# A change to a kernel

A Trainium2 kernel in raw Bass. Each change is traced through the code before it is run; then its result is given, and at the end why.

## The inputs

From the reference program:

~~~python
kernel_name = 'mk_seq_postln_d2_jaxref_r4_d88a14'
~~~

The reference program's inputs, by name, type and shape:

~~~text
L0_attn_x: float32 [4, 2048, 256]
L0_attn_Wq: float32 [256, 256]
L0_attn_bq: float32 [256]
L0_attn_Wk: float32 [256, 256]
L0_attn_bk: float32 [256]
L0_attn_Wv: float32 [256, 256]
L0_attn_bv: float32 [256]
L0_attn_Wo: float32 [256, 256]
L0_attn_bo: float32 [256]
L0_attn_orf: float32 [64, 16]
L0_ffn_w_gate: float32 [704, 256]
L0_ffn_w_up: float32 [704, 256]
L0_ffn_w_down: float32 [256, 704]
L1_attn_wq: float32 [256, 256]
L1_attn_wk_a: float32 [64, 256]
L1_attn_wk_b: float32 [256, 64]
L1_attn_wv_a: float32 [64, 256]
L1_attn_wv_b: float32 [256, 64]
L1_attn_wo: float32 [256, 256]
L1_ffn_w_router: float32 [256, 8]
L1_ffn_wi: float32 [8, 256, 1024]
L1_ffn_wo: float32 [8, 1024, 256]
~~~

## The kernel

This version passes the check below. Parts that the changes do not touch are left out, as marked.

~~~python
from contextlib import ExitStack
import numpy as np
import concourse.bass as bass
from concourse import mybir
F32 = mybir.dt.float32
BF16 = mybir.dt.bfloat16
I32 = mybir.dt.int32
U32 = mybir.dt.uint32
ALU = mybir.AluOpType
ACT = mybir.ActivationFunctionType
AX = mybir.AxisListType.X
P = 128
NT = 64
D = 256
CH = 16
EPS_LN = 1e-5
MAGIC = 1.5 * 2.0 ** 22
SLOTS = 1280
CAP = 160
ORDER = "MVMSSMBSMS"
START = 20
RATE = ((1, 1), (1, 1))
LEAD = 20
W4 = (34, 34)
KRATE = 40
class Done:
    def __init__(self, sem=None, value=None):
        self.sem, self.value, self.needed = sem, value, False
class Queue:
    def __init__(self, sem):
        self.sem, self.items = sem, []
    def do(self, fn):
        d = Done(self.sem)
        self.items.append((fn, d))
        return d
    def wait(self, *dones):
        for d in dones:
            if d is not None:
                d.needed = True
                self.items.append((None, d))
    def number(self):
        n = 0
        for fn, d in self.items:
            if fn is not None and d.needed and d.sem is self.sem:
                n += 1
                d.value = n
    def emit(self, eng):
        seen = {}
        for fn, d in self.items:
            if fn is None:
                if seen.get(id(d.sem), 0) < d.value:
                    eng.wait_ge(d.sem, d.value)
                    seen[id(d.sem)] = d.value
            else:
                ins = fn(eng)
                if d.sem is not self.sem:
                    ins.then_inc(d.sem, 16)
                elif d.needed:
                    ins.then_inc(d.sem, 1)
class Dmas:
    def __init__(self, queue, sems):
        self.queue, self.sems, self.n, self.last = queue, sems, 0, [None] * len(sems)
    def start(self, fn):
        i = self.n % len(self.sems)
        self.n += 1
        v = 16
        if self.last[i] is not None:
            self.queue.wait(self.last[i])
            v = self.last[i].value + 16
        d = Done(self.sems[i], v)
        self.queue.items.append((fn, d))
        self.last[i] = d
        return d
    def drain(self):
        self.queue.wait(*self.last)
def build(nc, t):
    with ExitStack() as ctx:
        program(nc, t, ctx)
def program(nc, t, ctx):
    def sb(name, shape, dt=F32):
        return ctx.enter_context(nc.sbuf_tensor(name, shape, dt))
    def sem(name):
        return ctx.enter_context(nc.semaphore(name))
    def dram(name, shape, dt=F32):
        return nc.dram_tensor(name, shape, dt, kind="Internal").ap()
    PE, AC, VE, PO, SP = (Queue(sem(n)) for n in ("s_pe", "s_act", "s_dve", "s_pool", "s_sp"))
    dma = Dmas(SP, [sem(f"s_d{i}") for i in range(24)])
    pdma = Dmas(PO, [sem(f"s_g{i}") for i in range(16)])
    ps = ctx.enter_context(nc.psum_tensor("ps", [P, 4096], F32))
    bank = lambda i, n=1: ps[:, 512 * i:512 * (i + n)]
    ident = sb("identity", [P, P])
    stat = sb("stat", [P, 8, 4, 6])
    mv = sb("mv", [P, 8, 4, 2])
    vpe = sb("vpe", [P, 8, 4])
    rstd = sb("rstd", [P, 8, 4])
    nhalf = sb("nhalf", [P, 4])
    ARENA = 52200
    arena = sb("arena", [P, ARENA])
    X = arena[:, 0:NT * D].rearrange("p (a b) -> p a b", a=NT)
    L = sb("L", [P, 64, 8])[:, :, :]
    top = [NT * D]
    def take(shape, dt=F32):
        n = int(np.prod(shape[1:]))
        w = n if dt in (F32, I32, U32) else (n + 1) // 2
        w = (w + 7) // 8 * 8
        v = arena[:, top[0]:top[0] + w]
        top[0] += w
        assert top[0] <= ARENA, top[0]
        if dt != F32:
            v = v.bitcast(dt)
        v = v[:, 0:n]
        if len(shape) == 3:
            v = v.rearrange("p (a b) -> p a b", a=shape[1])
        elif len(shape) == 4:
            v = v.rearrange("p (a b c) -> p a b c", a=shape[1], b=shape[2])
        elif len(shape) == 5:
            v = v.rearrange("p (a b c d) -> p a b c d", a=shape[1], b=shape[2], c=shape[3])
        return v
    def load(dst, src):
        return dma.start(lambda e: e.dma_start(dst, src))
    def copy(q, dst, src):
        if q is AC:
            return AC.do(lambda e: e.activation(dst, src, ACT.Copy))
        return q.do(lambda e: e.tensor_copy(dst, src))
    def mm(out, a, b, start=True, stop=True, skip=False):
        return PE.do(lambda e: e.matmul(out, a, b, start=start, stop=stop, skip_group_check=skip))
    def tr(out, a, n=P):
        return PE.do(lambda e: e.transpose(out, a, ident[0:n, 0:n]))
    def tt(q, out, a, b, op):
        return q.do(lambda e: e.tensor_tensor(out, a, b, op))
    def ts(q, out, a, s1, s2, op0, op1=None):
        if op1 is None:
            return q.do(lambda e: e.tensor_scalar(out, a, s1, None, op0))
        return q.do(lambda e: e.tensor_scalar(out, a, s1, s2, op0, op1))
    def stt(out, a, s, b, op0, op1):
        return VE.do(lambda e: e.scalar_tensor_tensor(out=out, in0=a, scalar=s, in1=b, op0=op0, op1=op1))
    def red(out, a, op, **k):
        return VE.do(lambda e: e.tensor_reduce(out, a, AX, op, **k))
    def act(out, a, f, bias=0.0, scale=1.0):
        return AC.do(lambda e: e.activation(out, a, f, bias=bias, scale=scale))
# ... lines 141 to 144 left out
    def norm_stats(v, written):
# ... lines 146 to 156 left out
        PO.wait(a, ready["nhalf"])
        vp = ts(PO, vpe[:, i, :], mv[:, i, :, 1], EPS_LN, None, ALU.add)
        PO.wait(vp)
        r = tt(PO, rstd[:, i, :], vpe[:, i, :], nhalf[:, :], ALU.pow)
        return i, r
    def norm_apply(v, i, r, q=None):
        q = q or VE
        q.wait(r)
        d = []
        for j in range(4):
            dst = v[:, j, :]
            m, s = mv[:, i, j, 0:1], rstd[:, i, j:j + 1]
            d.append(q.do(lambda e, dst=dst, m=m, s=s: e.tensor_scalar(dst, dst, m, s, ALU.subtract, ALU.mult)))
        return d
    def quant(x, n, sc, rs, xn, c, done, split=True):
# ... lines 172 to 180 left out
        VE.wait(d)
        d = ts(VE, rs, rs, 1.0 - 2.0 ** -24, None, ALU.mult)
        VE.wait(d)
        d = tt(VE, blk(xn), blk(x), wide(rs), ALU.mult)
        VE.wait(d)
        d = ts(VE, c.bitcast(I32), xn.bitcast(I32), 0x7F800000, None, ALU.bitwise_and)
        VE.wait(d)
        d = ts(VE, c, c, 1.0, MAGIC, ALU.max, ALU.mult)
# ... lines 189 to 191 left out
        q.wait(d)
        d = tt(q, xn, xn, c, ALU.subtract)
        def rescale(q):
            q.wait(d)
            return tt(q, blk(xn), blk(xn), wide(sc), ALU.mult)
# ... lines 197 to 201 left out
    bfree = [[] for _ in range(8)]
# ... lines 203 to 208 left out
    def weights():
        zero = VE.do(lambda e: e.memset(W, 0.0))
        SP.wait(zero)
        for g in range(2):
            xz = xin[g].rearrange("(p a) d -> p (a d)", p=P)
            cleared.extend(load(xz[:, 1280 * i:1280 * i + 1280], W[:, 0:1280]) for i in range(2))
            cleared.append(load(eo[g][SLOTS:SLOTS + 1, :], W[0:1, 0:256]))
        last = q = None
        for name, dst in (("wg", wgT), ("wu", wuT), ("wd", wdT)):
            SP.wait(*(cleared if name == "wg" else [q]))
            if name == "wd":
                d = [load(W[:, 0:1408].rearrange("p (a b) -> p a b", a=2), t["wd"].rearrange("(a p) b -> p a b", p=P))]
# ... lines 221 to 244 left out
    WT = {n: take([P, 2, 256]) for n in "qkvo"}
# ... lines 246 to 269 left out
    def fetch(C, buf, free):
        SP.wait(*free)
        return load(buf.rearrange("p a b -> p (a b)"), t["xT"][C, :, :])
    wl, bl = {}, {}
# ... lines 274 to 279 left out
    z = VE.do(lambda e: e.memset(Wblk, 0.0))
    SP.wait(z)
    ol = [load(Wblk[16 * h:16 * h + 16, 64 * h:64 * h + 64], t["orfT"]) for h in range(8)]
    VE.wait(*ol)
    wb = ts(VE, Wblk, Wblk, 0.5, None, ALU.mult)
    va_free = [[VE.do(lambda e, v=v: e.memset(v, 1.0))] for v in va]
    for v in kvV + kvD:
# ... lines 287 to 295 left out
    def residual(C):
        x = load(X[:, 4 * C:4 * C + 4, :], t["x"][512 * C:512 * C + 512, :].rearrange("(a p) d -> p a d", p=P))
        PO.wait(x, bl["o"])
        v = X[:, 4 * C:4 * C + 4, :]
        xo[C] = tt(PO, v, v, bvo["o"].unsqueeze(1).to_broadcast([P, 4, D]), ALU.add)
# ... lines 301 to 305 left out
    kvd = {}
    final0 = [None] * CH
    def keys(b):
        pend = None
        def products(f, i, j, pd, vd, first):
            PE.wait(pd, vd)
            if first:
                PE.wait(*bfree[3])
            for G in range(4):
                for k in range(4):
                    h = 8 * (G // 2) + 2 * k + G % 2
                    d = mm(bank(3)[32 * k:32 * k + 32, 64 * G:64 * G + 64], va[i][:, j, h, :], phi[f][:, 64 * h:64 * h + 64],
                           first and G == 0, False, True)
            fr["phi"][f] = [d]
            return d
        for c in range(4):
            C = 4 * b + c
# ... lines 323 to 356 left out
            for j in range(4):
# ... lines 358 to 369 left out
                a = ts(PO, phi[f], phi[f], 1e-6, 0.125, ALU.add, ALU.mult)
                if pend:
                    dk = products(*pend)
                    if pend[2] == 3:
                        va_free[pend[1]] = [dk]
                pend = (f, i, j, a, vd, c == 0 and j == 0)
                yield
            fr["kT"][i] = [d]
            fr["ns"][i] = [a]
        dk = products(*pend)
        va_free[i] = [dk]
        AC.wait(dk, *fr["kvS"])
        a = copy(AC, kvS, bank(3)[:, 0:256])
        bfree[3] = [a]
        yield
        PE.wait(a, ready["ident"], *bfree[0])
        for ht in range(2):
            d = tr(bank(0)[:, P * ht:P * ht + P], kvS[:, P * ht:P * ht + P])
        fr["kvS"] = [d]
        V, Dn = kvV[b % 2], kvD[b % 2]
# ... lines 390 to 395 left out
        bfree[0] = [kvd[b]]
        yield
    def queries(b, chunks, way):
        V, Dn = kvV[b % 2], kvD[b % 2]
        q2, stk, m2, sr, rB, phq, f, (b4, b5, b7) = way
        stats = None
        for c in chunks:
            C = 4 * b + c
# ... lines 404 to 418 left out
            if stats:
                final0[last] = norm_apply(*stats)
                stats = None
            PE.wait(s, *cl, *bfree[b4])
            for ht in range(2):
# ... lines 424 to 427 left out
            VE.wait(a, *f["sr"])
            r = tt(VE, sr[0:96, :], bank(b4)[0:96, :], stk[0:96, :], ALU.subtract)
            bfree[b4] = [r]
            VE.wait(r)
            copy(VE, stk[32:64, :], sr[32:64, :])
            m = copy(VE, m2[64:96, :], sr[64:96, :])
            VE.wait(m)
            m = tt(VE, stk[64:96, :], sr[64:96, :], m2[64:96, :], ALU.subtract)
            f["sr"] = [m]
            yield
# ... lines 438 to 474 left out
            for g in range(2):
                bb = (b7, b4)[g]
                PE.wait(at, wl["o"], *bfree[bb])
                for j in range(2):
                    for k in range(2):
                        T = 2 * g + j
# ... lines 481 to 492 left out
    def together(*gens):
        gens = list(gens)
        while gens:
            for g in list(gens):
                if next(g, gens) is gens:
                    gens.remove(g)
    for C in range(8):
        residual(C)
    xqd = [fetch(0, xq_[0], []), fetch(1, xq_[1], [])]
    def woven(*streams):
        at = [0.0] * len(streams)
        while True:
            k = min(range(len(streams)), key=lambda n: at[n])
            at[k] += 1.0 / streams[k][1]
            if next(streams[k][0], streams) is streams and k == 0:
                return
    early_w = weights()
    woven((keys(0), 34), (early_w, W4[0]))
    for b in range(3):
        k = keys(b + 1)
        woven((queries(b, range(4), way0), 49), (k, KRATE), (early_w, W4[1]))
        for _ in k:
            pass
        if b == 0:
            for _ in early_w:
                pass
            SP.wait(ready["w4_turned"])
            for C in range(8, CH):
                residual(C)
    own = lambda: [kvd[3]]
    bf = phi[0].bitcast(BF16)
    way1 = (k2[0], bf[:, 0:512], bf[:, 512:1024], phi[1][:, 0:512], phi[1][:, 512:1024],
            [v.rearrange("p a b c -> p (a b c)").rearrange("p (a b) -> p a b", a=4) for v in va],
            {"q2": own(), "rB": own(), "stk": own(), "sr": own(), "phq": [own(), own()]}, (0, 1, 3))
    together(queries(3, (0, 2), way0), queries(3, (1, 3), way1))
    top[0] = mark0
    s0 = [PE.items[-1][1], final0[-2][-1], final0[-1][-1]]
    NB = 4
    xq = [take([P, 256]) for _ in range(NB)]
    xc = [take([P, 256]) for _ in range(NB)]
    xs = [[take([P, 16]) for _ in range(2)] for _ in range(NB)]
    xqT = [take([P, 2, P]) for _ in range(2)]
    sg = [take([P, 704]) for _ in range(2)]
    hh = [take([P, 704]) for _ in range(NB)]
    hn = [take([P, 704]) for _ in range(NB)]
    hc = [take([P, 704]) for _ in range(NB)]
    hs = [[take([P, 44]) for _ in range(2)] for _ in range(NB)]
    hT = [take([P, 6, P]) for _ in range(2)]
    for q in (AC, VE, PO, PE, SP):
        q.wait(*s0)
    xq_free, hn_free = [[] for _ in range(NB)], [[] for _ in range(NB)]
    xqT_free, hT_free = [[], []], [[], []]
    sg_free = [[], []]
    done1 = {}
    def quant_x(T):
        i = T % NB
        return quant(X[:, T, :], 256, xs[i][0], xs[i][1], xq[i], xc[i], final0[T // 4] + xq_free[i])(PO)
    def turn_x(T, xd):
        i, b = T % NB, T % 2
        PE.wait(xd, *bfree[7])
        for k in range(2):
            d = tr(bank(7)[:, 256 + k * P:256 + (k + 1) * P], xq[i][:, k * P:(k + 1) * P])
        xq_free[i] = [d]
        AC.wait(d, *xqT_free[b])
        a = copy(AC, xqT[b], bank(7)[:, 256:512].rearrange("p (a b) -> p a b", a=2))
        bfree[7] = [a]
        return a
    def up(T, a):
        i, b = T % NB, T % 2
        PE.wait(a, ready["w4"])
        for w, b0 in ((wgT, 0), (wuT, 2)):
            PE.wait(*bfree[b0], *bfree[b0 + 1])
            for k in range(2):
                for n in range(2):
                    d = mm(bank(b0 + n)[:, 0:352], xqT[b][:, k, :], w[:, k, n * 352:(n + 1) * 352], k == 0, k == 1)
            if b0 == 0:
                AC.wait(d, *sg_free[b])
                v = bank(0, 2).rearrange("p (a b) -> p a b", a=2)[:, :, 0:352]
                s = act(sg[b].rearrange("p (a b) -> p a b", a=2), v, ACT.Silu)
                bfree[0] = bfree[1] = [s]
        xqT_free[b] = [d]
        VE.wait(s, d, *hn_free[i])
        v = bank(2, 2).rearrange("p (a b) -> p a b", a=2)[:, :, 0:352]
        h = tt(VE, hh[i].rearrange("p (a b) -> p a b", a=2), v, sg[b].rearrange("p (a b) -> p a b", a=2), ALU.mult)
        bfree[2] = bfree[3] = [h]
        sg_free[b] = [h]
        return h
    def quant_h(T, hd):
        i = T % NB
        return quant(hh[i], 704, hs[i][0], hs[i][1], hn[i], hc[i], [hd])
    def turn_h(T, qd):
        i, b = T % NB, T % 2
        PE.wait(qd, *bfree[4], *bfree[5])
        for g in range(2):
            for k in range(3):
                kk = 3 * g + k
                n = 64 if kk == 5 else P
                d = PE.do(lambda e, g=g, k=k, kk=kk, n=n: e.transpose(bank(4 + g)[0:n, k * P:(k + 1) * P],
                                                                     hn[i][:, kk * P:kk * P + n], ident[:, :]))
            if g == 0:
                AC.wait(d, *hT_free[b])
                a = copy(AC, hT[b][:, 0:3, :].rearrange("p a b -> p (a b)"), bank(4)[:, 0:384])
                bfree[4] = [a]
            else:
                AC.wait(d)
                a1 = copy(AC, hT[b][:, 3:5, :].rearrange("p a b -> p (a b)"), bank(5)[:, 0:256])
                a2 = copy(AC, hT[b][0:64, 5, :], bank(5)[0:64, 256:384])
                bfree[5] = [a2]
        hn_free[i] = [d]
        return a, a1, a2
    def down(T, turned):
        b = T % 2
        PE.wait(*turned, *bfree[7])
        for k in range(6):
            n = 64 if k == 5 else P
            d = mm(bank(7)[:, 0:256], hT[b][0:n, k, :], wdT[0:n, k, :], k == 0, k == 5)
        hT_free[b] = [d]
        VE.wait(d)
        w = tt(VE, X[:, T, :], bank(7)[:, 0:256], X[:, T, :], ALU.add)
        bfree[7] = [w]
        return w
    final1 = []
    stored1 = []
    x1d = dram("x1d", (8192, D))
    x2d = dram("x2d", (8192, D))
    qd = dram("qd", (4, 6, 256, 2048), BF16)
    kd = dram("kd", (4, 6, 256, 2048), BF16)
    vdr = dram("vdr", (4, 16, 4, P, P))
    top1 = top[0]
    hi3 = top[0]
    wqR = take([P, 2, 256])
    wkaT = take([P, 2, P])
    wkR = take([P, 256])
    wvb = take([P, 256])
    wo1 = take([P, 2, 256])
    wr8 = take([P, 2, 8])
    sel = take([P, 68])
    eb = take([P, 4, 256])
    route_at = top[0]
    vst = [take([P, 16, 32]) for _ in range(2)]
    x2T = take([P, 2, 512])
    lat = take([P, 512])
    parts = take([P, 3, 2, 512], BF16)
    pres = take([P, 2, 512])
    stack_at = top[0]
    QM = take([P, 4, 2048], BF16)
    KM = take([P, 4, 2048], BF16)
    mxr = take([P, 16])
    mrow = take([P, 2, P], BF16)
    mres = take([P, P])
    mx4s = [take([P, 16, 4])]
    top[0] = 0
    QS = take([P, 8, 2048], BF16)
    KS = take([P, 8, 2048], BF16)
    VA = [take([P, 16, 128]) for _ in range(2)]
    Pb = [take([P, 512]) for _ in range(8)]
    at2s = [take([P, 16, 256]) for _ in range(2)]
    low3 = top[0]
    xc2 = take([P, 4, 256])
    Ob = take([P, 512])
    aT2 = take([P, 2, P])
    rT2 = take([P, 2, P])
    den = take([P, 16])
    mx4s.append(take([P, 16, 4]))
    assert top[0] <= top1, (top[0], top1)
    rot = eb[:, 0, :].rearrange("p (a b) -> p a b", a=2)
    wq1 = eb[:, 1:3, :]
    wkb = eb[:, 3, 0:128].rearrange("p (a b) -> p a b", a=2)
    l1 = [load(eb[:, 0, :], t["rot"]), load(wq1.rearrange("p a b -> p (a b)"), t["wq1"]),
          load(eb[:, 3, 0:128], t["wkb"])]
    l2 = [load(wkaT.rearrange("p a b -> p (a b)"), t["wkvaT"]), load(wvb[64:128, :], t["wvbT"]),
          load(wo1.rearrange("p a b -> p (a b)"), t["wo1T"]), load(sel, t["sel"]),
          load(wr8.rearrange("p a b -> p (a b)"), t["wr"])]
    PE.wait(*l1, *bfree[6])
    for k in range(2):
        for o in range(2):
            d = mm(bank(6)[:, 256 * k + P * o:256 * k + P * o + P], wq1[:, o, k * P:(k + 1) * P], rot[:, o, :])
    AC.wait(d)
    wq_d = copy(AC, wqR.rearrange("p a b -> p (a b)"), bank(6))
    PE.wait(wq_d)
    for o in range(2):
        dk_ = mm(bank(6)[0:64, P * o:P * o + P], wkb[:, o, :], rot[:, o, :])
    AC.wait(dk_)
    wk_d = copy(AC, wkR[0:64, :], bank(6)[0:64, 0:256])
    bfree[6] = [wk_d]
    vst_free = [[VE.do(lambda e, v=v: e.memset(v, 1.0))] for v in vst]
    PBF = [[] for _ in range(8)]
    slot_free = [[] for _ in range(8)]
    final2, stored2 = [], []
    VA_free = [[], []]
    mrow_free, Ob_free, at2_free = [], [], [[], []]
    nu = [0]
    pf = {"xc": [], "x2": [], "lat": [], "parts": [], "pres": [], "eb": [dk_, d], "aT": [], "rT": []}
    prepared = {}
    def prep(b, bks):
        st, n = [], 0
        def nb():
            nonlocal n
            n += 1
            bb = bks[n % len(bks)]
            PE.wait(*bfree[bb])
            return bb
        for c in range(4):
            C = 4 * b + c
            if b:
                xv = xc2
                SP.wait(*pf["xc"])
                xd = [load(xc2, x1d[512 * C:512 * C + 512, :].rearrange("(a p) d -> p a d", p=P))]
            else:
                xv = X[:, 4 * C:4 * C + 4, :]
                xd = final1[C]
            yield
            PE.wait(*xd)
            for k in range(2):
                bb = nb()
                for j in range(4):
                    d = tr(bank(bb)[:, j * P:(j + 1) * P], xv[:, j, k * P:(k + 1) * P])
                AC.wait(d, *pf["x2"])
                e = copy(AC, x2T[:, k, :], bank(bb))
                bfree[bb] = [e]
                yield
            if b:
                pf["xc"] = [d]
            PE.wait(e, *l2)
            bb = nb()
            for k in range(2):
                d = mm(bank(bb), wkaT[:, k, :], x2T[:, k, :], k == 0, k == 1)
            AC.wait(d, *pf["lat"])
            la = copy(AC, lat, bank(bb))
            bfree[bb] = [la]
            yield
            for w, dr in (("q", qd), ("k", kd)):
                PO.wait(*pf["parts"])
                rs = []
                for ht in range(2):
                    PE.wait(wq_d, wk_d)
                    bb = nb()
                    if w == "q":
                        for k in range(2):
                            d = mm(bank(bb), wqR[:, k, ht * P:(ht + 1) * P], x2T[:, k, :], k == 0, k == 1)
                        pf["x2"] = [d]
                    else:
                        PE.wait(la)
                        d = mm(bank(bb), wkR[0:64, ht * P:(ht + 1) * P], lat[0:64, :])
                    AC.wait(d, *pf["pres"])
                    a = copy(AC, pres[:, ht, :], bank(bb))
                    bfree[bb] = [a]
                    rs.append(a)
                    yield
                PO.wait(*rs)
                l = copy(PO, parts[:, 0, :, :], pres)
                PO.wait(l)
                l = tt(PO, pres, pres, parts[:, 0, :, :], ALU.subtract)
                PO.wait(l)
                l = copy(PO, parts[:, 1, :, :], pres)
                PO.wait(l)
                l = tt(PO, parts[:, 2, :, :], pres, parts[:, 1, :, :], ALU.subtract)
                pf["pres"] = [l]
                SP.wait(l)
                pf["parts"] = []
                for n_, i in enumerate((0, 1, 0, 1, 2, 0) if w == "q" else (0, 0, 1, 1, 0, 2)):
                    dst = dr[b, n_, :, 512 * c:512 * c + 512].rearrange("(a p) t -> p a t", p=P)
                    pf["parts"].append(load(dst, parts[:, i, :, :]))
                st += pf["parts"]
                yield
            for j in range(4):
                PE.wait(la)
                bb = nb()
                d = mm(bank(bb)[:, 0:256], lat[64:128, j * P:(j + 1) * P], wvb[64:128, :])
                AC.wait(d, *vst_free[j % 2])
                v = copy(AC, vst[j % 2][:, :, 0:16], bank(bb)[:, 0:256].rearrange("p (a b) -> p a b", a=16))
                bfree[bb] = [v]
                SP.wait(v)
                vst_free[j % 2] = [load(vdr[b, 4 * c + j].rearrange("g p c -> p g c"),
                                        vst[j % 2].rearrange("p (g a) b -> p g (a b)", g=4))]
                st += vst_free[j % 2]
                yield
            pf["lat"] = [d]
        prepared[b] = st
    groups = [(b, g) for b in range(4) for g in range(4)]
    def fetch_group(n):
        b, g = groups[n]
        SP.wait(*prepared[b])
        ld = []
        for i in range(4):
            h = 4 * g + i
            s = 4 * (n % 2) + i
            SP.wait(*slot_free[s])
            ld += [load(QS[0:96, s, :], qd[b, :, 16 * h:16 * h + 16, :]),
                   load(KS[0:96, s, :], kd[b, :, 16 * h:16 * h + 16, :])]
        SP.wait(*VA_free[n % 2])
        ld.append(load(VA[n % 2], vdr[b, :, g].rearrange("k p c -> p k c")))
        return ld
    def fetch_max(n, i, free):
        b, g = groups[n]
        h = 4 * g + i
        SP.wait(*prepared[b], *free)
        return [load(m[r:r + 64, i, :], dr[b, 0:4, 16 * h:16 * h + 16, :])
                for m, dr in ((QM, qd), (KM, kd)) for r in (0, 64)]
    rows = {}
    mtile = [0]
    mbanks = [6]
    def maxima():
        nonlocal mrow_free
        lds = [fetch_max(0, i, []) for i in range(4)]
        mx_free = [[], []]
        for n in range(16):
            for qc in range(4):
                mx4 = mx4s[qc % 2]
                for i in range(4):
                    PE.wait(*lds[i])
                    for q in range(4):
                        qt = 4 * qc + q
                        for kc in range(4):
                            bb = mbanks[mtile[0] % len(mbanks)]
                            mtile[0] += 1
                            r = slice(64 * (kc % 2), 64 * (kc % 2) + 64)
                            PE.wait(*bfree[bb])
                            d = mm(bank(bb), QM[r, i, qt * P:(qt + 1) * P], KM[r, i, kc * 512:(kc + 1) * 512])
                            if len(mbanks) == 1:
                                yield
                            VE.wait(d, *mx_free[qc % 2])
                            m = red(mx4[:, 4 * i + q, kc:kc + 1], bank(bb), ALU.max)
                            bfree[bb] = [m]
                            yield
                    if qc == 3 and n < 15:
                        while groups[n + 1][0] not in prepared:
                            background()
                        lds[i] = fetch_max(n + 1, i, [d])
                VE.wait(m)
                m = red(mxr, mx4, ALU.max, negate=True)
                mx_free[qc % 2] = [m]
                yield
                PE.wait(m, *bfree[4])
                d = tr(bank(4)[0:16, 0:P], mxr)
                AC.wait(d, *mrow_free)
                a = copy(AC, mres[0:16, :], bank(4)[0:16, 0:P])
                bfree[4] = [a]
                yield
                PO.wait(a)
                m = copy(PO, mrow[0:16, 0, :], mres[0:16, :])
                PO.wait(m)
                m = tt(PO, mres[0:16, :], mres[0:16, :], mrow[0:16, 0, :], ALU.subtract)
                PO.wait(m)
                m = copy(PO, mrow[0:16, 1, :], mres[0:16, :])
                mrow_free = []
                for i in range(4):
                    s = 4 * (n % 2) + i
                    SP.wait(m, *slot_free[s])
                    mrow_free += [load(QS[96 + k:97 + k, s, qc * 512:(qc + 1) * 512], mrow[4 * i:4 * i + 4, k, :]) for k in range(2)]
                rows[n, qc] = mrow_free
    def finish(b, w, quarters=range(4)):
        at2 = at2s[b % 2]
        for q4 in quarters:
            T0 = 16 * b + 4 * q4
            SP.wait(*pf["eb"])
            ed = load(eb, x1d[P * T0:P * T0 + 512, :].rearrange("(a p) d -> p a d", p=P))
            wr = []
            for j in range(4):
                T = 4 * q4 + j
                PE.wait(w, *bfree[4])
                for k in range(2):
                    d = tr(bank(4)[:, k * P:(k + 1) * P], at2[:, T, k * P:(k + 1) * P])
                AC.wait(d, *pf["aT"])
                a = copy(AC, aT2.rearrange("p a b -> p (a b)"), bank(4)[:, 0:256])
                bfree[4] = [a]
                at2_free[b % 2] = [d]
                yield
                PE.wait(a, *bfree[4])
                for k in range(2):
                    d = mm(bank(4)[:, 0:256], aT2[:, k, :], wo1[:, k, :], k == 0, k == 1)
                pf["aT"] = [d]
                VE.wait(d, ed)
                wr.append(tt(VE, eb[:, j, :], bank(4)[:, 0:256], eb[:, j, :], ALU.add))
                bfree[4] = [wr[-1]]
                yield
            st = norm_stats(eb, wr)
            yield
            yield
            f = norm_apply(eb, *st)
            final2.append(f)
            SP.wait(*f)
            sd = load(x2d[P * T0:P * T0 + 512, :].rearrange("(a p) d -> p a d", p=P), eb)
            stored2.append(sd)
            yield
            for j in range(4):
                PE.wait(*f, *bfree[4])
                for k in range(2):
                    d = tr(bank(4)[:, k * P:(k + 1) * P], eb[:, j, k * P:(k + 1) * P])
                AC.wait(d, *pf["rT"])
                a = copy(AC, rT2.rearrange("p a b -> p (a b)"), bank(4)[:, 0:256])
                bfree[4] = [a]
                yield
                PE.wait(a, *bfree[4])
                for k in range(2):
                    dd = mm(bank(4)[:, 0:8], rT2[:, k, :], wr8[:, k, :], k == 0, k == 1)
                pf["rT"] = [dd]
                VE.wait(dd)
                c = copy(VE, L[:, T0 + j, :], bank(4)[:, 0:8])
                bfree[4] = [c]
                yield
            pf["eb"] = [sd, d]
            ready["L"] = c
    bg = []
    def background():
        while bg:
            try:
                next(bg[0])
                return
            except StopIteration:
                bg.pop(0)
    def attend(n, ld):
        nonlocal Ob_free
        b, g = groups[n]
        at2 = at2s[b % 2]
        slots = [4 * (n % 2) + i for i in range(4)]
        steps = [(qc, kt) for qc in range(4) for kt in range(16)]
        exps = []
        done = []
        def scores(st, i):
            qc, kt = steps[st]
            if st == 0:
                PE.wait(*ld, ones_d)
            if kt == 0:
                while (n, qc) not in rows:
                    next(mx)
                PE.wait(*rows[n, qc])
            b0 = nu[0] % 3
            f = nu[0] % 8
            nu[0] += 1
            s = slots[i]
            PE.wait(*bfree[b0])
            d = mm(bank(b0), KS[0:98, s, kt * P:(kt + 1) * P], QS[0:98, s, qc * 512:(qc + 1) * 512])
            AC.wait(d, *PBF[f])
            a = act(Pb[f], bank(b0), ACT.Exp, scale=0.25)
            bfree[b0] = [a]
            exps.append((f, a))
            return d
        def values(st):
            qc, kt = steps[st]
            four = [exps.pop(0) for _ in range(4)]
            PE.wait(*[a for _, a in four])
            if kt == 0:
                PE.wait(*bfree[3])
            for i in range(4):
                d = mm(bank(3)[32 * i:32 * i + 32, :], VA[n % 2][:, kt, 32 * i:32 * i + 32], Pb[four[i][0]], kt == 0, kt == 15)
            for f, _ in four:
                PBF[f] = [d]
            return d
        def close(qc, d):
            nonlocal Ob_free
            AC.wait(d, *Ob_free)
            o = copy(AC, Ob, bank(3))
            bfree[3] = [o]
            yield
            PE.wait(o, *l2, *bfree[4])
            for i in range(4):
                d = mm(bank(4)[:, 68 * i:68 * i + 68], Ob[:, i * P:(i + 1) * P], sel)
            Ob_free = [d]
            v = bank(4)[:, 0:272].rearrange("p (a b) -> p a b", a=4)
            VE.wait(d)
            r = VE.do(lambda e: e.reciprocal(den.rearrange("p (a b) -> p a b", a=4), v[:, :, 64:68]))
            VE.wait(r, *at2_free[b % 2])
            for i in range(4):
                w = tt(VE, at2[:, 4 * qc + i, 64 * g:64 * g + 64].rearrange("p (a b) -> p a b", a=4),
                       v[:, i, 0:64].rearrange("p (a b) -> p a b", a=4),
                       den[:, 4 * i:4 * i + 4].unsqueeze(2).to_broadcast([P, 4, 16]), ALU.mult)
            bfree[4] = [w]
            done.append(w)
            if n == 15:
                bg.append(finish(3, w, [qc]))
        closing = iter(())
        for st in range(66):
            head = 0
            for part in ORDER:
                if part == "M":
                    next(mx, None)
                elif part == "S" and st < 64:
                    sc = scores(st, head)
                    head += 1
                elif part == "V" and st > 1:
                    d = values(st - 2)
                    if (st - 1) % 16 == 0:
                        closing = close((st - 1) // 16 - 1, d)
                        next(closing)
                    elif (st - 1) % 16 == 1:
                        next(closing, None)
                elif part == "B" and (st % 2 or n == 15):
                    background()
        next(closing, None)
        for s in slots:
            slot_free[s] = [sc]
        VA_free[n % 2] = [d]
        return done[-1]
    top[0] = route_at
    tri = take([P, 256])
    trib = take([P, 256], BF16)
    seg = take([P, 512])
    iot0 = take([P, 32, 8])
    iot1 = take([P, 32, 8])
    pr = take([P, 32, 8])
    tmp = take([P, 32, 8])
    m1 = take([P, 32])
    mk = take([P, 2, 32, 8])
    M = take([P, 8, 2, 32], BF16)
    tot = take([P, 512])
    inc = take([P, 512])
    pos = take([P, 512])
    slotf = take([P, 2, 32])
    gk = take([P, 2, 64])
    sloti = take([P, 2, 64], U32)
    assert top[0] <= stack_at, (top[0], stack_at)
    top[0] = low3
    XF = [take([P, 4, 256]) for _ in range(2)]
    xf_free = [[], []]
    top[0] = hi3
    xr = [take([P, 2, 256]) for _ in range(2)]
    er = [take([P, 2, 256])]
    top[0] = stack_at
    er.append(take([P, 2, 256]))
    xrT = [take([P, 2, 160]) for _ in range(2)]
    h3 = [take([P, 8, 160]) for _ in range(2)]
    yb = [take([P, 256]) for _ in range(16)]
    assert top[0] <= ARENA, top[0]
    wi, wo = [], []
    for o in (0, 8192, 24576, 4096, 12288, 16384, 20480, 28672):
        top[0] = o
        wi.append(take([P, 2, 1024]))
        wo.append(take([P, 8, 256]))
    disp, wloads, eod, slots_d = {}, {}, {}, {}
    def route(g):
        free = prepared[3] + pf["pres"] + pf["lat"] + pf["x2"] + pf["parts"]
        Lg = L[:, 32 * g:32 * g + 32, :]
        bc8 = lambda v: v.unsqueeze(2).to_broadcast([P, 32, 8])
        if g == 0:
            SP.wait(*free)
            VE.wait(*free)
            VE.wait(load(tri, t["tri"]), load(seg, t["seg"]),
# ... lines 1031 to 1036 left out
        VE.wait(c1)
        c1 = tt(VE, tmp, Lg, bc8(m1), ALU.subtract)
        yield
        AC.wait(c1)
# ... lines 1041 to 1072 left out
        bfree[4] = [c1]
# ... lines 1074 to 1076 left out
        VE.wait(c1)
        c1 = tt(VE, inc, inc, tot, ALU.subtract)
        yield
        PE.wait(*bfree[4])
# ... lines 1081 to 1083 left out
        bfree[4] = [c1]
# ... lines 1085 to 1098 left out
        VE.wait(c1)
        c1 = ts(VE, slotf, slotf, float(SLOTS), None, ALU.min)
        VE.wait(c1)
        slots_d[g] = copy(VE, sloti[:, :, 32 * g:32 * g + 32], slotf)
        yield
    def fetch_x(T, i):
        SP.wait(*xf_free[i], *stored2)
        return load(XF[i], x2d[P * T:P * T + 512, :].rearrange("(a p) d -> p a d", p=P))
    def dispatch(g, bufs):
# ... lines 1108 to 1111 left out
        for c in range(8):
# ... lines 1113 to 1116 left out
            for j in range(4):
                for k in range(2):
                    T = 32 * g + 4 * c + j
                    ds.append(pdma.start(lambda e, T=T, k=k, i=i, j=j: e.indirect_dma_start(
                        out=xin[g][:, :], out_offset=bass.IndirectOffsetOnAxis(ap=sloti[:, k, T:T + 1], axis=0),
                        in_=XF[i][:, j, :], in_offset=None, bounds_check=SLOTS - 1, oob_is_err=False)))
                yield
            xf_free[i] = ds
            disp[g] += ds
    def wload(e_, free):
        SP.wait(*free)
        wloads[e_] = [load(wi[e_].rearrange("p a b -> p (a b)"), t["wi"][e_, :, :]),
                      load(wo[e_].rearrange("p a b -> p (a b)"), t["wo2"][e_, :, :])]
    xr_d = {}
    ef = {n: [[], []] for n in ("xr", "xrT", "h3", "er")}
    def xr_load(g, e_):
        i = e_ % 2
        SP.wait(*disp[g], *ef["xr"][i])
        xr_d[e_] = load(xr[i][0:80], xin[g][CAP * e_:CAP * e_ + CAP, :].rearrange("(a p) d -> p a d", p=80))
    def turn(e_):
        i = e_ % 2
        PE.wait(xr_d[e_], *bfree[0])
        for k in range(2):
            for s in range(2):
                d = tr(bank(0)[:, 160 * k + 80 * s:160 * k + 80 * s + 80], xr[i][0:80, s, k * P:(k + 1) * P], 80)
        ef["xr"][i] = [d]
        AC.wait(d, *ef["xrT"][i])
        a = copy(AC, xrT[i].rearrange("p a b -> p (a b)"), bank(0)[:, 0:320])
        bfree[0] = [a]
        return a
    def experts(g):
# ... lines 1148 to 1151 left out
        for e_ in range(8):
# ... lines 1153 to 1179 left out
            bfree[4] = [a]
            SP.wait(a)
            ef["er"][i] = [load(eo[g][CAP * e_:CAP * e_ + CAP, :].rearrange("(a p) d -> p a d", p=80), er[i][0:80])]
            eod[g] += ef["er"][i]
# ... lines 1184 to 1186 left out
    def close_block(T0, i, ys, xd):
        VE.wait(xd)
        for j in range(4):
            for k in range(2):
                y, yd = ys[2 * j + k]
                VE.wait(yd)
                w = stt(XF[i][:, j, :], yb[y], gk[:, k, T0 + j:T0 + j + 1], XF[i][:, j, :], ALU.mult, ALU.add)
                yfree[y] = [w]
                VE.wait(w)
        f = norm_apply(XF[i], *norm_stats(XF[i], [w]))
        SP.wait(*f)
        xf_free[i] = [load(t["out"][P * T0:P * T0 + 512, :].rearrange("(a p) d -> p a d", p=P), XF[i])]
    def combine(g):
        PO.wait(*eod[g])
        for c in range(8):
# ... lines 1202 to 1204 left out
            for j in range(4):
                for k in range(2):
                    y = 8 * i + 2 * j + k
                    PO.wait(*yfree[y])
                    ys.append((y, pdma.start(lambda e, T=T0 + j, k=k, y=y: e.indirect_dma_start(
                        out=yb[y], out_offset=None, in_=eo[g][:, :],
                        in_offset=bass.IndirectOffsetOnAxis(ap=sloti[:, k, T:T + 1], axis=0),
                        bounds_check=SLOTS, oob_is_err=False))))
# ... lines 1213 to 1219 left out
    def early():
        yield from prep(0, [6])
        for _ in range(2 * 63):
            next(mx)
            yield
    side = early()
# ... lines 1226 to 1228 left out
    def settle(T0, xv, st):
        f = norm_apply(xv, *st)
        SP.wait(*f)
        stored1.append(load(x1d[P * T0:P * T0 + 512, :].rearrange("(a p) d -> p a d", p=P), xv))
        final1.append(f)
    xts, hts = {0: turn_x(0, xds[0])}, {}
    for T in range(NT + 3):
        k = (0, 0) if T < START else RATE[0 in prepared]
        for _ in range(k[0]):
            next(side, None)
        if 0 <= T - 1 < NT:
            qds[T - 1] = quant_h(T - 1, hds[T - 1])
# ... lines 1241 to 1248 left out
        for _ in range(k[1]):
            next(side, None)
        if T < NT:
            hds[T] = up(T, xts[T])
# ... lines 1253 to 1261 left out
    s1 = [PE.items[-1][1], final1[-1][-1], bfree[4][0], bfree[0][0]]
    for q in (AC, VE, PO, PE, SP):
        q.wait(*s1, *stored1)
    while 0 not in prepared:
        next(side)
    mbanks[:] = [5, 6, 7]
    ones_d = VE.do(lambda e: e.memset(KS[96:98, :, :], 1.0))
    ld = {0: fetch_group(0)}
    while (0, 0) not in rows:
        next(mx)
    for _ in range(LEAD):
        next(mx)
    for n, (b, g) in enumerate(groups):
        if g == 0 and b < 3:
# ... lines 1276 to 1278 left out
        if n == 15:
            for e_ in range(2):
                wload(e_, slot_free[0] + slot_free[1] + slot_free[2] + slot_free[3])
        if n + 1 < 16:
            while groups[n + 1][0] not in prepared:
# ... lines 1284 to 1290 left out
    s2 = [PE.items[-1][1], final2[-1][-1], AC.items[-1][1], ready["L"]]
    for q in (AC, VE, PO, PE, SP):
        q.wait(*s2)
    SP.wait(*stored2)
    for q in (AC, VE, PO):
        q.wait(*stored2)
    for e_ in range(2, 8):
        wload(e_, [])
    def second():
        yield from route(1)
        yield from dispatch(1, [0, 1])
    together(experts(0), second())
    together(experts(1), combine(0))
    for _ in combine(1):
        pass
    close_block(*mixed.pop())
    dma.drain()
    pdma.drain()
    for q in (PE, AC, VE, PO, SP):
        q.number()
    block = ctx.enter_context(nc.Block())
    @block.tensor
    def _(eng):
        PE.emit(eng)
    @block.scalar
    def _(eng):
        AC.emit(eng)
    @block.vector
    def _(eng):
        VE.emit(eng)
    @block.gpsimd
    def _(eng):
        PO.emit(eng)
    @block.sync
    def _(eng):
        SP.emit(eng)
def layout(inputs):
    f = lambda a: np.ascontiguousarray(np.asarray(a))
# ... lines 1329 to 1358 left out
    inv = (1.0 / 10000.0 ** (np.arange(0, 16, 2, dtype=np.float32) / 16)).astype(np.float32)
    ang = np.arange(16, dtype=np.float32)[:, None] * inv[None, :]
    cos, sin = np.cos(ang), np.sin(ang)
    r = np.zeros((2, P, P), np.float32)
# ... lines 1363 to 1388 left out
def kernel(**inputs):
    import concourse.bacc as _bacc
    from concourse.bass_utils import run_bass_kernel_spmd as _run
    nc = _bacc.Bacc("TRN2", target_bir_lowering=False, num_devices=1)
    arrays = layout(inputs)
    t = {n: nc.dram_tensor("in_" + n, v.shape, mybir.dt.from_np(v.dtype), kind="ExternalInput").ap() for n, v in arrays.items()}
    t["out"] = nc.dram_tensor("out_y", (8192, D), F32, kind="ExternalOutput").ap()
    build(nc, t)
    r = _run(nc, [{"in_" + n: v for n, v in arrays.items()}], core_ids=[0])
    return r.results[0]["out_y"].reshape(4, 2048, D)
~~~

## The check

Each version is built for the chip and then run in the instruction-level simulator with its race detector on. The run must end, and the outputs must be finite and agree with the reference within bounds. A version can fail by a data race, a semaphore race, a deadlock, NaN or inf, wrong values, a read of memory that it has not written, or a refusal by the build. The simulator fills memory that was never written with NaN and refuses most reads of bytes that still belong to an earlier tile.

## Change 1, to the kernel above

~~~diff
--- before.py
+++ after.py
@@ -17,7 +17,7 @@
 MAGIC = 1.5 * 2.0 ** 22
 SLOTS = 1280
 CAP = 160
-ORDER = "MVMSSMBSMS"
+ORDER = "SMVMSSMBSM"
 START = 20
 RATE = ((1, 1), (1, 1))
 LEAD = 20
@@ -623,7 +623,7 @@
     wqR = take([P, 2, 256])
     wkaT = take([P, 2, P])
     wkR = take([P, 256])
-    wvb = take([P, 256])
+    wvb = wkR
     wo1 = take([P, 2, 256])
     wr8 = take([P, 2, 8])
     sel = take([P, 68])
@@ -641,11 +641,12 @@
     mrow = take([P, 2, P], BF16)
     mres = take([P, P])
     mx4s = [take([P, 16, 4])]
+    Pb9 = take([P, 512])
     top[0] = 0
     QS = take([P, 8, 2048], BF16)
     KS = take([P, 8, 2048], BF16)
     VA = [take([P, 16, 128]) for _ in range(2)]
-    Pb = [take([P, 512]) for _ in range(8)]
+    Pb = [take([P, 512]) for _ in range(8)] + [Pb9]
     at2s = [take([P, 16, 256]) for _ in range(2)]
     low3 = top[0]
     xc2 = take([P, 4, 256])
@@ -676,7 +677,7 @@
     wk_d = copy(AC, wkR[0:64, :], bank(6)[0:64, 0:256])
     bfree[6] = [wk_d]
     vst_free = [[VE.do(lambda e, v=v: e.memset(v, 1.0))] for v in vst]
-    PBF = [[] for _ in range(8)]
+    PBF = [[] for _ in range(9)]
     slot_free = [[] for _ in range(8)]
     final2, stored2 = [], []
     VA_free = [[], []]
@@ -792,10 +793,30 @@
     rows = {}
     mtile = [0]
     mbanks = [6]
+    def into_rows(n, qc, m):
+        nonlocal mrow_free
+        PE.wait(m, *bfree[4])
+        d = tr(bank(4)[0:16, 0:P], mxr)
+        AC.wait(d, *mrow_free)
+        a = copy(AC, mres[0:16, :], bank(4)[0:16, 0:P])
+        bfree[4] = [a]
+        yield
+        PO.wait(a)
+        m = copy(PO, mrow[0:16, 0, :], mres[0:16, :])
+        PO.wait(m)
+        m = tt(PO, mres[0:16, :], mres[0:16, :], mrow[0:16, 0, :], ALU.subtract)
+        PO.wait(m)
+        m = copy(PO, mrow[0:16, 1, :], mres[0:16, :])
+        mrow_free = []
+        for i in range(4):
+            s = 4 * (n % 2) + i
+            SP.wait(m, *slot_free[s])
+            mrow_free += [load(QS[96 + k:97 + k, s, qc * 512:(qc + 1) * 512], mrow[4 * i:4 * i + 4, k, :]) for k in range(2)]
+        rows[n, qc] = mrow_free
     def maxima():
-        nonlocal mrow_free
         lds = [fetch_max(0, i, []) for i in range(4)]
         mx_free = [[], []]
+        pend, age = iter(()), 0
         for n in range(16):
             for qc in range(4):
                 mx4 = mx4s[qc % 2]
@@ -804,6 +825,9 @@
                     for q in range(4):
                         qt = 4 * qc + q
                         for kc in range(4):
+                            age += 1
+                            if age in (6, 12):
+                                next(pend, None)
                             bb = mbanks[mtile[0] % len(mbanks)]
                             mtile[0] += 1
                             r = slice(64 * (kc % 2), 64 * (kc % 2) + 64)
@@ -822,25 +846,12 @@
                 VE.wait(m)
                 m = red(mxr, mx4, ALU.max, negate=True)
                 mx_free[qc % 2] = [m]
-                yield
-                PE.wait(m, *bfree[4])
-                d = tr(bank(4)[0:16, 0:P], mxr)
-                AC.wait(d, *mrow_free)
-                a = copy(AC, mres[0:16, :], bank(4)[0:16, 0:P])
-                bfree[4] = [a]
-                yield
-                PO.wait(a)
-                m = copy(PO, mrow[0:16, 0, :], mres[0:16, :])
-                PO.wait(m)
-                m = tt(PO, mres[0:16, :], mres[0:16, :], mrow[0:16, 0, :], ALU.subtract)
-                PO.wait(m)
-                m = copy(PO, mrow[0:16, 1, :], mres[0:16, :])
-                mrow_free = []
-                for i in range(4):
-                    s = 4 * (n % 2) + i
-                    SP.wait(m, *slot_free[s])
-                    mrow_free += [load(QS[96 + k:97 + k, s, qc * 512:(qc + 1) * 512], mrow[4 * i:4 * i + 4, k, :]) for k in range(2)]
-                rows[n, qc] = mrow_free
+                for _ in pend:
+                    pass
+                pend = into_rows(n, qc, m)
+                age = 0
+        for _ in pend:
+            pass
     def finish(b, w, quarters=range(4)):
         at2 = at2s[b % 2]
         for q4 in quarters:
@@ -918,7 +929,7 @@
                     next(mx)
                 PE.wait(*rows[n, qc])
             b0 = nu[0] % 3
-            f = nu[0] % 8
+            f = nu[0] % 9
             nu[0] += 1
             s = slots[i]
             PE.wait(*bfree[b0])
~~~

### Trace

1. The hunks in order.
 - `ORDER` becomes "SMVMSSMBSM".
 - `wvb = wkR` drops 256 words from the arena.
 - `Pb9 = take([P, 512])` goes after `mx4s`, and `Pb` gets nine entries.
 - `PBF` gets nine lists.
 - `into_rows` takes over the second half of the maxima step: bank 4, `mxr`, `mres`, `mrow`, QS rows 96 and 97.
 - `maxima` gains `pend` and `age`, calls `next(pend, None)` at ages 6 and 12, and loses two yields per `qc`.
 - `maxima` also drops its `nonlocal`, and flushes `pend` per `qc` and at the end.
 - `scores` uses `nu[0] % 9`.

2. ORDER. The old string has four S, four M, one V and one B; the new one has the same counts. `head` therefore runs 0..3, and `values` still pops four. At step st the queue `exps` holds 8 entries from st-2 and st-1 plus one new one. `exps.pop(0)` takes the oldest four, which belong to st-2. The heads match.

3. Nine buffers. Does head 0, now issued before V, overwrite a Pb not yet consumed? At step st, head 0 has nu = 4st, and its buffer was last used by nu = 4st-9.
 - That is head 3 of step st-3, because 4(st-3)+3 = 4st-9. `values(st-3)` was emitted in step st-1 and set `PBF[f] = [d]`.
 - Head 1 comes after V, and its predecessor 4st-8 is head 0 of st-2, just released by `values(st-2)`.
 - First trips: nu 0..8 find empty lists. nu = 8 (st=2, head 0) uses Pb9 fresh. nu = 9 is head 1 and finds buffer 0 released by `values(0)`.
 - Last trips: steps 64 and 65 issue only values, so `exps` is empty before the next group. nu reaches 256 after one group; 256-9 = 247 is in step 61, released long before.
 With eight buffers the reordered head 0 would have needed 4st-8, which is unreleased; `% 9` closes that.

4. Bank 3 and close. At st=17, `values(15)` is followed by `next(closing)`, which sets `bfree[3] = [o]`. At st=18, `values(16)` has kt=0 and waits on `*bfree[3]`. The score issued before V touches only banks 0..2 and waits on `*bfree[b0]`. `slot_free[s] = [sc]` still names the last score (step 63, head 3), and `VA_free` still takes the d of `values(63)`. These hold.

5. Alias `wvb = wkR`. Writers: `load(wvb[64:128, :], t["wvbT"])` and `copy(AC, wkR[0:64, :], ...)`. Readers: `wkR[0:64, ...]` and `wvb[64:128, :]`. The partitions 0..63 and 64..127 are disjoint, and both stop at 256 words. The wvb read comes after `PE.wait(e, *l2)`; the wkR read comes after `PE.wait(wq_d, wk_d)`. No byte is shared.

6. Later overlays at `hi3`. xr takes 1024 words and er[0] takes 512. Formerly er[0] lay over wvb and half of wo1; now it lies over words 1024..1535, exactly wo1. Is wo1 still read when er[0] is written? wo1 is read in `finish`; the printed main program calls `experts` only after every compute queue waits on `s2`, whose first item is the last PE instruction. xr ends at word 1024, the end of wkR. Prep's last use of that precedes `route`, which waits on `prepared[3]`.

7. Space. From hi3:
 - wqR 512, wkaT 256, wkR 256, wo1 512, wr8 16, sel 72, eb 1024 sum to 2648.
 - vst through pres add 5120.
 - QM and KM add 8192.
 - mxr, mrow, mres and mx4s add 336, and Pb9 adds 512.
 The total is 16808 words against 16552 before. `mark0` is set in a left-out line. If it follows only X (16384) and the three transposed weights (1408+1408+1536), it is 20736. The MLP tiles add 1024+1024+128+512+1408+8448+384+1536 = 14464, so top1 = 35200. The low-side assert needs 34896, which agrees. The end is then 52008 of 52200, so 192 words (768 bytes) are free. Without the alias it would be 52264, over the limit, which matches the purpose of the alias. The margin rests on that reading of mark0.

8. Pb9's neighbours. The late overlay from stack_at is er 512 + xrT 640 + h3 2560 + yb 4096 = 7808 words, below the 8192 of QM and KM, so it never reaches Pb9. Earlier contents are closed by the waits on `s0` and `s1`. Each Pb9 read follows its Exp through `PE.wait(*[a for _, a in four])`. The route region keeps its size, because both ends shift by 256.

9. `into_rows` and mxr. mxr has one copy. Can the next `red(mxr, mx4, ...)` overwrite it before the delayed transpose reads it? The transpose is issued at age 6, before the sixth matmul of the next qc. The reductions of tiles 6..64 do `VE.wait(d, ...)` on matmuls behind the transpose. The Trainium skill's TensorE page states that MATMULs complete in program order, and a transpose is one. `VE.wait(m)` then precedes the next red. The overwrite is ordered.

10. mres and mrow. `AC.wait(d, *mrow_free)` reads the previous loads; stage two sets them at age 12, before the next stage one. Those loads waited on PO's last copy, which covers mres too. PO has a wait between each pair of dependent operations, as before. `nonlocal mrow_free` moved to the function that assigns it.

11. Bank 4. Stage one waits on `*bfree[4]`, transposes, copies and sets `bfree[4] = [a]` before its yield. `close` and `finish` likewise complete each use between yields. Route's exact bank 4 lines are partly left out; into_rows enters between generator steps just as before.

12. Pace. Each qc formerly cost 66 nexts (64 tiles plus 2), 264 per group, matching 66 steps × 4 M. Now it costs 64, or 256 per group, so mx gains 8 per group. Does it overrun a slot still in use?
 - rows[0,0] appears around tile 76 (64+12). With LEAD 20 the position is about 96, and attend n ends near 360+264n.
 - rows[n+2,0], which writes attend n's slots, comes near 256n+588. For n=13 that is 3792+124 = 3916, against 3696+96 = 3792. It comes after `slot_free` is set. For n=0 it is 588 against 360.

13. Prefetch into the next batch. `fetch_max` for group 4 is at position about 960, in attend 3; for group 12 at about 3008, in attend 11. The start of the prep generator at g==0 is in a left-out line; under it prep(1) and prep(3) would have been queued at attends 0 and 8. The `while` with `background()` then finishes.

14. Exhaustion. 4096 yields end the generator; attend 15 starts near 4056, so `next(mx, None)` ends it around step 10, flushing the last pend. rows[15,3] is needed at step 48 and exists, so the unguarded `next(mx)` is not reached.

15. Early phase. At most 126 nexts with one bank make 63 tiles, all in qc 0. `pend` is an empty iterator, so `maxima` touches neither bank 4 nor mx4s[1] during the MLP.

16. Deadlock. Every wait names a Done already placed in a queue, including the moved ones, so no cycle can form.

17. Weighing. No fault was found. The riskiest new access is the delayed read of mxr in `into_rows`, closed by `VE.wait(d, *mx_free[qc % 2])` on later matmuls; next is head 0's Pb reuse, closed by `% 9`. The residual doubt is the 768-byte margin through mark0. The forecast is a pass.

Verdict before the run: it passes the check (chance of passing: 90 in 100).

### Result

The version passed the check.

## Why change 1 passed

A near version failed with a data race:

~~~text
RaceCondition: Single-core race (core 0)
WRITE(arena) without proper synchronization with prior op READ(arena) which is PE instruction #3862, but this WRITE is only synchronized with PE instructions through #3860.
Prior Instruction I-4945 :  PE Matmult out=[dt.float32@ps_set+1536:[[4096, 32], [1, 512]]] in=[dt.float32@arena_set+20480:[[52200, 128], [1, 512]], dt.float32@arena_set+16384:[[52200, 128], [1, 32]]] start_tensor_calc=True stop_tensor_calc=False tile_size=(128, 32) tile_position=(0, 0) 
[cut]
~~~

From that version to this one:

~~~diff
--- before.py
+++ after.py
@@ -624,5 +624,5 @@
     wkaT = take([P, 2, P])
     wkR = take([P, 256])
-    wvb = take([P, 256])
+    wvb = wkR
     wo1 = take([P, 2, 256])
     wr8 = take([P, 2, 8])
@@ -642,9 +642,10 @@
     mres = take([P, P])
     mx4s = [take([P, 16, 4])]
+    Pb9 = take([P, 512])
     top[0] = 0
     QS = take([P, 8, 2048], BF16)
     KS = take([P, 8, 2048], BF16)
     VA = [take([P, 16, 128]) for _ in range(2)]
-    Pb = [take([P, 512]) for _ in range(8)]
+    Pb = [take([P, 512]) for _ in range(8)] + [Pb9]
     at2s = [take([P, 16, 256]) for _ in range(2)]
     low3 = top[0]
@@ -677,5 +678,5 @@
     bfree[6] = [wk_d]
     vst_free = [[VE.do(lambda e, v=v: e.memset(v, 1.0))] for v in vst]
-    PBF = [[] for _ in range(8)]
+    PBF = [[] for _ in range(9)]
     slot_free = [[] for _ in range(8)]
     final2, stored2 = [], []
@@ -929,5 +930,5 @@
                 PE.wait(*rows[n, qc])
             b0 = nu[0] % 3
-            f = nu[0] % 8
+            f = nu[0] % 9
             nu[0] += 1
             s = slots[i]
~~~

`ORDER` now starts with "S", so head 0 of step st takes its `Pb` buffer before `values(st - 2)` has been emitted. Its Exp is guarded only by `AC.wait(d, *PBF[f])`, and `PBF[f]` is filled only when `values` runs.

With `nu[0] % 8`, head 0 (nu = 4st) reuses the buffer of nu = 4st-8. That is head 0 of step st-2, whose read comes later on PE. The near version's message fits. The prior read is a bank 3 matmul (`ps_set+1536`) with `start_tensor_calc=True`. It reads arena word 20480, which is `Pb[0]` after QS, KS and VA (8192 + 8192 + 4096 words), and `VA[0]` at 16384, so it is head 0 at kt = 0. The writer is cut from the message; it is likely the Exp two steps later. That Exp waits for its own score matmul, issued before the values matmuls, which fits "only synchronized with PE instructions through #3860" against #3862.

With `nu[0] % 9` the previous user is nu = 4st-9, head 3 of step st-3. `values(st - 3)` ran in step st-1, so `PBF[f]` names its read. Heads 1 to 3 come after "V". The alias `wvb = wkR` gives back 256 of the 512 words that Pb9 takes, and uses disjoint partitions. The rule comes from the code and the message: a buffer's recorded reader must exist before its next writer collects the wait.

On a chip. No chip run of this version is shown, and a pass in the simulator leaves that open.

The trace in hindsight. Step 3 decided it: it derived 4st-9 against 4st-8 and said that eight buffers would leave head 0 unreleased, which is what the near run shows. Step 17 ranked the `mxr` read first and the `Pb` reuse next, but both were closed with the right lines. The recounts agree: 16808 words from `hi3`, 34896 on the low side, 256 nexts against 264, and 3916 against 3792 for n = 13. Step 7 rested on a guess for `mark0`. The pass settles that the `take` assertions hold, not that 192 words are free. Steps 11 and 13 leaned partly on left-out lines of route and of the main loop; the pass supports them in the simulator only.

To carry over. When a producer is moved ahead of the consumer that records a buffer's release, recompute which earlier use the ring index lands on and check that its reader is already recorded; here the move needed nine buffers instead of eight.
